# A change to a kernel

A Trainium2 kernel in Tile for eight cores. Each change is traced through the code before it is run; then its result is given, and at the end why.

## The inputs

From the reference program:

~~~python
kernel_name = 'mk_seq_postln_d1_jaxref_r8_9aef4d'
~~~

The reference program's inputs, by name, type and shape, before any split over the cores:

~~~text
L0_attn_x: bfloat16 [2, 2048, 128]
L0_attn_Wq: bfloat16 [128, 512]
L0_attn_Wk: bfloat16 [128, 512]
L0_attn_Wv: bfloat16 [128, 128]
L0_attn_Wb: bfloat16 [128, 4]
L0_attn_Wg: bfloat16 [128, 128]
L0_attn_Wo: bfloat16 [128, 128]
L0_attn_norm_w: bfloat16 [32]
L0_ffn_gate_w: bfloat16 [8, 128]
L0_ffn_w1: bfloat16 [8, 128, 448]
L0_ffn_w2: bfloat16 [8, 448, 128]
L0_ffn_w3: bfloat16 [8, 128, 448]
~~~

## The kernel

This version passes the check below.

~~~python
import numpy as np
import ml_dtypes
import concourse.bass as bass
from concourse import mybir
BF = mybir.dt.bfloat16
F32 = mybir.dt.float32
U32 = mybir.dt.uint32
U16 = mybir.dt.uint16
I32 = mybir.dt.int32
ACT = mybir.ActivationFunctionType
ALU = mybir.AluOpType
AX = mybir.AxisListType
NOSYNC = mybir.DependencyInfo(mybir.DependencyClass.NoSync, mybir.DependencyReason.DATA)
HEADS = ("core_b", "hbm")
N_EXP, F_DIM, CAP = 8, 448, 640.0
LEVELS = (2, 4, 8, 16, 32, 64)
def input_shard_spec():
    return {
        "L0_attn_Wq": (None, HEADS),
        "L0_attn_Wk": (None, HEADS),
        "L0_attn_Wv": (None, HEADS),
        "L0_attn_Wb": (None, HEADS),
        "L0_attn_Wg": (None, HEADS),
    }
def _bf(a):
    return np.ascontiguousarray(a, dtype=np.float32).astype(ml_dtypes.bfloat16)
def _tables():
    i = np.arange(128)
    row, col = i[:, None], i[None, :]
    up_incl = (row <= col).astype(np.float32)
    low1 = ((row == col + 1) & (col % 2 == 0))[:, 0::2]
    up1 = ((row == col - 1) & (col % 2 == 1))[:, 1::2]
    parts = {"up_incl": up_incl, "low1": low1, "up1": up1}
    for n in LEVELS:
        off = (row // n == col // n - 1) & ((col // n) % 2 == 1)
        parts["lv%d" % n] = off.reshape(128, 64 // n, 2, n)[:, :, 1, :].reshape(128, 64)
    parts["t16"] = (row // 16 == col // 16) & (row <= col)
    parts["ones16"] = row // 16 == np.arange(8)[None, :]
    offs, at = {}, 0
    for nm, p in parts.items():
        offs[nm] = (at, at + p.shape[1])
        at += p.shape[1]
    tab = np.concatenate([np.asarray(p, np.float32) for p in parts.values()], axis=1)
    k = np.arange(64)
    kr, kc, mc = k[:, None] // 8, k[:, None] % 8, col // 16
    less = np.stack([(kc < mc) | ((kc == mc) & (kr < r)) for r in range(8)])
    return tab, offs, less
def kernel(tc, ins, outs):
    nc = tc.nc
    x, out = ins["L0_attn_x"], outs[0]
    grp = [list(range(8))]
    pid = nc.sync.partition_id()
    bidx = nc.s_assert_within(pid >> 2, 0, 1)
    tab, coff, less = _tables()
    cdram = nc.inline_tensor(_bf(tab), name="consts_tbl")
    ldram = nc.inline_tensor(_bf(less), name="less_tbl")
    with (
        tc.sbuf_pool(name="per", bufs=1) as per,
        tc.sbuf_pool(name="wrk", bufs=2) as wrk,
        tc.sbuf_pool(name="ffn", bufs=3) as ffn,
    ):
        from contextlib import ExitStack
        pa = ExitStack()
        pF = pa.enter_context(tc.psum_pool(name="pF", bufs=3))
        pP1 = pa.enter_context(tc.psum_pool(name="pP1", bufs=1))
        pQ = pa.enter_context(tc.psum_pool(name="pQ", bufs=2))
        pS = pa.enter_context(tc.psum_pool(name="pS", bufs=1))
        warm = per.tile([128, 2], F32, name="warm")
        nc.vector.memset(warm[:], 0.0)
        nc.scalar.activation(warm[:, 0:1], warm[:, 1:2], ACT.Silu)
        wsrc = per.tile([128, 512], BF, name="wsrc")
        nc.vector.memset(wsrc[:], 0.0)
        wps = pQ.tile([128, 512], F32, name="wps", tag="Q")
        for i in range(9):
            nc.tensor.matmul(wps[:], lhsT=wsrc[:, 0:128], rhs=wsrc[:], start=True, stop=True)
        ident = per.tile([128, 128], BF, name="ident")
        nc.gpsimd.memset(ident[:], 0.0)
        nc.gpsimd.affine_select(ident[:], ident[:], pattern=[[-1, 128]], base=0, channel_multiplier=1, compare_op=ALU.not_equal, fill=1.0)
        xn = per.tile([128, 16, 128], BF, name="xn")
        wqk = per.tile([128, 2, 128], BF, name="wqk")
        wvgb = per.tile([128, 65], BF, name="wvgb")
        con = per.tile([128, tab.shape[1]], BF, name="con")
        nw16 = per.tile([128, 32], BF, name="nw16")
        nc.scalar.dma_start(out=wqk[:, 0, :], in_=ins["L0_attn_Wk"][:, :])
        nc.scalar.dma_start(out=con[:], in_=cdram[:, :])
        nc.gpsimd.dma_start(out=wvgb[:, 0:32], in_=ins["L0_attn_Wv"][:, :])
        nc.gpsimd.dma_start(out=wvgb[:, 32:64], in_=ins["L0_attn_Wg"][:, :])
        nc.gpsimd.dma_start(out=wvgb[:, 64:65], in_=ins["L0_attn_Wb"][:, :])
        nc.gpsimd.dma_start(out=nw16[:], in_=ins["L0_attn_norm_w"][:].unsqueeze(0).to_broadcast([128, 32]))
        for g in range(4):
            nc.sync.dma_start(
                out=xn[:, g * 4:(g + 1) * 4, :],
                in_=x[bass.ds(bidx, 1), g * 512:(g + 1) * 512, :].rearrange("o (c p) f -> p (o c) f", p=128),
            )
            if g == 0:
                nc.sync.dma_start(out=wqk[:, 1, :], in_=ins["L0_attn_Wq"][:, :])
        wo = per.tile([128, 128], BF, name="wo")
        nc.sync.dma_start(out=wo[:], in_=ins["L0_attn_Wo"][:, :])
        gw = per.tile([8, 128], BF, name="gw")
        nc.sync.dma_start(out=gw[:], in_=ins["L0_ffn_gate_w"][:, :])
        xr = per.tile([128, 2, 2, 128], BF, name="xr")
        for h in range(2):
            for b in range(2):
                nc.sync.dma_start(
                    out=xr[:, h, b, :],
                    in_=x[b].rearrange("(h c r t) f -> h r c t f", h=2, c=8, r=8)[h, bass.ds(pid, 1)].rearrange("o c t f -> (o c) t f"),
                )
        sless = per.tile([64, 128], BF, name="sless")
        nc.sync.dma_start(out=sless[:], in_=ldram[bass.ds(pid, 1)].rearrange("o k m -> (o k) m"))
        w1 = per.tile([128, 8, F_DIM], BF, name="w1")
        w3 = per.tile([128, 8, F_DIM], BF, name="w3")
        w2 = per.tile([128, 4, 8, 128], BF, name="w2")
        nc.gpsimd.memset(w2[64:128, :, 3, :], 0.0)
        nc.gpsimd.memset(w2[0:64, :, 4, :], 0.0)
        w2d = ins["L0_ffn_w2"]
        for p in range(4):
            nc.sync.dma_start(out=w1[:, 2 * p:2 * p + 2, :], in_=ins["L0_ffn_w1"][2 * p:2 * p + 2].rearrange("e m f -> m e f"))
            nc.sync.dma_start(out=w3[:, 2 * p:2 * p + 2, :], in_=ins["L0_ffn_w3"][2 * p:2 * p + 2].rearrange("e m f -> m e f"))
            nc.sync.dma_start(out=w2[:, p, 0:3, :], in_=w2d[2 * p, 0:384].rearrange("(j q) m -> q j m", q=128))
            nc.sync.dma_start(out=w2[0:64, p, 3, :], in_=w2d[2 * p, 384:448])
            nc.sync.dma_start(out=w2[64:128, p, 4, :], in_=w2d[2 * p + 1, 0:64])
            nc.sync.dma_start(out=w2[:, p, 5:8, :], in_=w2d[2 * p + 1, 64:448].rearrange("(j q) m -> q j m", q=128))
        w1f = w1[:].rearrange("m e f -> m (e f)")
        w3f = w3[:].rearrange("m e f -> m (e f)")
        def cst(nm):
            a, b = coff[nm]
            return con[:, a:b]
        TU, lvb = [], []
        for g in range(4):
            TU.append(per.tile([128, 2, 512], BF, name="TU%d" % g))
        for s in range(2):
            lvb.append(per.tile([128, 6, 512], BF, name="lvb%d" % s))
        def preset(ap, n, eng):
            eng.tensor_copy(ap.rearrange("p l (c f) -> p (l c) f", f=128), ident[:].unsqueeze(1).to_broadcast([128, n, 128]))
        preset(TU[0][:], 8, nc.vector)
        preset(TU[1][:], 8, nc.vector)
        preset(lvb[0][:], 24, nc.vector)
        preset(lvb[1][:], 24, nc.vector)
        nhalf = per.tile([128, 4], F32, name="nhalf")
        nc.gpsimd.memset(nhalf[:], -0.5)
        ones1 = per.tile([128, 1], BF, name="ones1")
        nc.gpsimd.memset(ones1[:], 1.0)
        nwb = per.tile([128, 32], F32, name="nwb")
        nc.gpsimd.tensor_copy(nwb[:], nw16[:])
        S_ps = pS.tile([128, 32], F32, name="S_ps")
        uO = pS.tile([128, 3, 4, 32], F32, name="uO")
        st = {"S": None, "prev": None}
        G = [dict() for _ in range(4)]
        def front(g):
            d = G[g]
            tp = pF.tile([128, 512], BF, name="tp", tag="F")
            for c in range(4):
                nc.tensor.transpose(tp[:, c * 128:(c + 1) * 128], xn[:, g * 4 + c, :], ident[:])
            xT = wrk.tile([128, 512], BF, name="xT")
            nc.vector.tensor_copy(xT[:], tp[:])
            pkT = pF.tile([128, 512], F32, name="pkT", tag="F")
            nc.tensor.matmul(pkT[:], lhsT=wqk[:, 0, :], rhs=xT[:], start=True, stop=True)
            pv = pF.tile([128, 280], F32, name="pv", tag="F")
            pv4 = pv[:, 0:260].rearrange("p (c f) -> p c f", c=4)
            for c in range(4):
                nc.tensor.matmul(pv4[:, c, :], lhsT=xT[:, c * 128:(c + 1) * 128], rhs=wvgb[:], start=True, stop=True)
            sq = wrk.tile([128, 512], BF, name="sq")
            nc.scalar.activation(sq[:], pkT[:], ACT.Square)
            kT = wrk.tile([128, 512], BF, name="kT")
            nc.scalar.copy(kT[:], pkT[:])
            for c in range(4):
                nc.tensor.matmul(pv[:, 264 + c:265 + c], lhsT=sq[:, c * 128:(c + 1) * 128], rhs=ones1[:], start=True, stop=True)
            bt = wrk.tile([128, 4], F32, name="bt")
            nc.scalar.activation(bt[:], pv4[:, :, 64], ACT.Tanh, scale=0.5)
            w = wrk.tile([128, 4], F32, name="w")
            nc.vector.tensor_scalar(w[:], pv[:, 264:268], 1e-12, None, ALU.add)
            nc.vector.tensor_scalar(bt[:], bt[:], 0.5, 0.5, ALU.mult, ALU.add)
            rec = wrk.tile([128, 4], F32, name="rec")
            nc.vector.reciprocal(rec[:], w[:])
            nd = wrk.tile([128, 4], F32, name="nd")
            nc.vector.scalar_tensor_tensor(nd[:], bt[:], -1.0, rec[:], ALU.mult, ALU.mult)
            pG = pF.tile([128, 4, 128], F32, name="pG", tag="F")
            for c in range(4):
                sl = slice(c * 128, (c + 1) * 128)
                nc.tensor.matmul(pG[:, c, :], lhsT=kT[:, sl], rhs=kT[:, sl], start=True, stop=True)
            Mi = wrk.tile([128, 512], BF, name="Mi", bufs=3)
            nc.vector.tensor_tensor(Mi[:].rearrange("p (c f) -> p c f", c=4), pG[:], nd[:].unsqueeze(2).to_broadcast([128, 4, 128]), ALU.mult)
            d["T"], d["U"] = TU[g][:, 0, :], TU[g][:, 1, :]
            l1 = pF.tile([128, 2, 4, 64], F32, name="l1", tag="F")
            for c in range(4):
                Mc = Mi[:, c * 128:(c + 1) * 128]
                nc.tensor.matmul(l1[:, 1, c, :], lhsT=Mc, rhs=ident[:].rearrange("p (k w) -> p k w", w=2)[:, :, 1], start=True, stop=True)
            for c in range(4):
                Mc = Mi[:, c * 128:(c + 1) * 128]
                nc.tensor.matmul(l1[:, 0, c, :], lhsT=ident[:], rhs=Mc.rearrange("p (k w) -> p k w", w=2)[:, :, 0], start=True, stop=True)
            nc.vector.copy_predicated(
                d["U"].rearrange("p (c k w) -> p c k w", c=4, w=2)[:, :, :, 1],
                cst("up1").bitcast(U16).unsqueeze(1).to_broadcast([128, 4, 64]), l1[:, 1])
            nc.vector.copy_predicated(
                d["T"].rearrange("p (c k w) -> p c k w", c=4, w=2)[:, :, :, 0],
                cst("low1").bitcast(U16).unsqueeze(1).to_broadcast([128, 4, 64]), l1[:, 0])
            d.update(kT=kT, Mi=Mi, xT=xT, pv4=pv4, bt=bt, w=w, nd=nd)
        def front2(g):
            d = G[g]
            kT, xT, pv4, bt, w, nd = (d[k] for k in ("kT", "xT", "pv4", "bt", "w", "nd"))
            y = wrk.tile([128, 4], F32, name="y")
            nc.gpsimd.tensor_tensor(y[:], w[:], nhalf[:], ALU.pow)
            nc.gpsimd.tensor_tensor(y[:], y[:], bt[:], ALU.mult)
            vt = per.tile([128, 4, 32], BF, name="vt%d" % g)
            nc.vector.tensor_tensor(vt[:], pv4[:, :, 0:32], y[:].unsqueeze(2).to_broadcast([128, 4, 32]), ALU.mult)
            sg = wrk.tile([128, 4, 32], F32, name="sg")
            nc.scalar.activation(sg[:], pv4[:, :, 32:64], ACT.Silu)
            pq = pF.tile([128, 512], F32, name="pq", tag="F")
            nc.tensor.matmul(pq[:], lhsT=wqk[:, 1, :], rhs=xT[:], start=True, stop=True)
            qT = per.tile([128, 512], BF, name="qT%d" % g)
            nc.scalar.activation(qT[:], pq[:], ACT.Copy, scale=float(128 ** -0.5))
            pk = pF.tile([128, 4, 128], F32, name="pk", tag="F")
            for c in range(4):
                nc.tensor.matmul(pk[:, c, :], lhsT=xT[:, c * 128:(c + 1) * 128], rhs=wqk[:, 0, :], start=True, stop=True)
            kt = per.tile([128, 4, 128], BF, name="kt%d" % g)
            nc.scalar.copy(kt[:], pk[:])
            kd = per.tile([128, 4, 128], BF, name="kd%d" % g)
            nc.gpsimd.tensor_tensor(kd[:], kt[:], nd[:].unsqueeze(2).to_broadcast([128, 4, 128]), ALU.mult)
            pP = pF.tile([128, 4, 128], F32, name="pP", tag="F")
            for c in range(4):
                sl = slice(c * 128, (c + 1) * 128)
                nc.tensor.matmul(pP[:, c, :], lhsT=kT[:, sl], rhs=qT[:, sl], start=True, stop=True)
            PT = per.tile([128, 4, 128], BF, name="PT%d" % g)
            nc.vector.tensor_tensor(PT[:], pP[:], cst("up_incl").unsqueeze(1).to_broadcast([128, 4, 128]), ALU.mult)
            px = pF.tile([128, 2, 2, 128], F32, name="px", tag="F")
            for q in range(2):
                ca, cb = slice(q * 256, q * 256 + 128), slice(q * 256 + 128, q * 256 + 256)
                nc.tensor.matmul(px[:, 0, q, :], lhsT=kT[:, cb], rhs=kT[:, ca], start=True, stop=True)
                nc.tensor.matmul(px[:, 1, q, :], lhsT=kT[:, ca], rhs=qT[:, cb], start=True, stop=True)
            Mx = per.tile([128, 2, 128], BF, name="Mx%d" % g)
            nc.vector.tensor_tensor(Mx[:], px[:, 0], nd[:].rearrange("p (q w) -> p q w", w=2)[:, :, 1:2].to_broadcast([128, 2, 128]), ALU.mult)
            Px = per.tile([128, 2, 128], BF, name="Px%d" % g)
            nc.scalar.copy(Px[:], px[:, 1])
            gwt = per.tile([128, 4, 32], F32, name="gwt%d" % g)
            nc.gpsimd.tensor_tensor(gwt[:], sg[:], nwb[:].unsqueeze(1).to_broadcast([128, 4, 32]), ALU.mult)
            d.update(kt=kt, kd=kd, vt=vt, qT=qT, PT=PT, gwt=gwt, Mx=Mx, Px=Px)
        def lv_views(g, li):
            d = G[g]
            n = LEVELS[li]
            def ck(ap, w):
                return ap.rearrange("p (c k w n) -> p c k w n", c=4, w=2, n=n)[:, :, :, w, :]
            def fl(ap, w):
                return ap.rearrange("p (k w n) -> p k w n", w=2, n=n)[:, :, w, :]
            return n, d["T"], d["U"], d["Mi"], lvb[g % 2][:, li, :], ck, fl
        def lv_a(g, li):
            n, T, U, Mi, P1, ck, fl = lv_views(g, li)
            p1 = pP1.tile([128, 4, 64], F32, name="p1", tag="P")
            for c in range(4):
                nc.tensor.matmul(p1[:, c, :].rearrange("p (k n) -> p k n", n=n), lhsT=Mi[:, c * 128:(c + 1) * 128], rhs=ck(U, 1)[:, c], start=True, stop=True)
            nc.vector.copy_predicated(
                ck(P1, 1),
                cst("lv%d" % n).bitcast(U16).rearrange("p (k n) -> p k n", n=n).unsqueeze(1).to_broadcast([128, 4, 64 // n, n]),
                p1[:].rearrange("p c (k n) -> p c k n", n=n))
        def lv_b(g, li):
            n, T, U, Mi, P1, ck, fl = lv_views(g, li)
            last = n == 64
            ptu = pQ.tile([128, 2, 256], F32, name="ptu", tag="Q")
            for c in range(4):
                nc.tensor.matmul(ptu[:, 1, c * 64:(c + 1) * 64].rearrange("p (k n) -> p k n", n=n), lhsT=T[:, c * 128:(c + 1) * 128], rhs=ck(P1, 1)[:, c], start=True, stop=True)
            for c in range(0, 4, 2 if last else 1):
                nc.tensor.matmul(ptu[:, 0, c * 64:(c + 1) * 64].rearrange("p (k n) -> p k n", n=n), lhsT=P1[:, c * 128:(c + 1) * 128], rhs=ck(T, 0)[:, c], start=True, stop=True)
            nc.scalar.copy(fl(U, 1), ptu[:, 1, :].rearrange("p (k n) -> p k n", n=n))
            if not last:
                nc.scalar.copy(fl(T, 0), ptu[:, 0, :].rearrange("p (k n) -> p k n", n=n))
            else:
                nc.scalar.copy(T.rearrange("p (c h) -> p c h", h=64)[:, 0::4], ptu[:, 0, :].rearrange("p (c h) -> p c h", h=64)[:, 0::2])
        def invert2(ga, gb):
            lv_a(ga, 0)
            lv_a(gb, 0)
            for li in range(6):
                lv_b(ga, li)
                if li < 5:
                    lv_a(ga, li + 1)
                lv_b(gb, li)
                if li < 5:
                    lv_a(gb, li + 1)
        def wmat(g):
            d = G[g]
            T, U, kd = d["T"], d["U"], d["kd"]
            ux = pQ.tile([128, 2, 2, 128], F32, name="ux", tag="Q")
            for q in range(2):
                nc.tensor.matmul(ux[:, 0, q, :], lhsT=d["Mx"][:, q, :], rhs=U[:, q * 256 + 128:q * 256 + 256], start=True, stop=True)
            p2 = wrk.tile([128, 2, 128], BF, name="p2")
            nc.scalar.copy(p2[:], ux[:, 0])
            for q in range(2):
                nc.tensor.matmul(ux[:, 1, q, :], lhsT=T[:, q * 256:q * 256 + 128], rhs=p2[:, q, :], start=True, stop=True)
            Ux = per.tile([128, 2, 128], BF, name="Ux%d" % g)
            nc.vector.tensor_copy(Ux[:], ux[:, 1])
            pW = pQ.tile([128, 4, 128], F32, name="pW", tag="Q")
            for c in range(4):
                nc.tensor.matmul(pW[:, c, :], lhsT=kd[:, c, :], rhs=U[:, c * 128:(c + 1) * 128], start=True, stop=c % 2 == 0)
                if c % 2:
                    nc.tensor.matmul(pW[:, c, :], lhsT=kd[:, c - 1, :], rhs=Ux[:, c // 2, :], start=False, stop=True)
            nW = per.tile([128, 4, 128], BF, name="nW%d" % g)
            nc.scalar.copy(nW[:], pW[:])
            d.update(nW=nW, Ux=Ux)
        def chain(g):
            d = G[g]
            kt, vt, qT, PT, Px, nW, U, Ux = (d[k] for k in ("kt", "vt", "qT", "PT", "Px", "nW", "U", "Ux"))
            o = 1 + g % 2
            def mm(dst, lhsT, rhs, start=False):
                return nc.tensor.matmul(dst, lhsT=lhsT, rhs=rhs, start=start, stop=True, skip_group_check=True)
            for c in range(4):
                m = mm(uO[:, 0, c, :], U[:, c * 128:(c + 1) * 128], vt[:, c, :], c == 0)
                if c == 0 and st["prev"] is not None:
                    tc.add_manual_dep(m.ins, st["prev"].ins.name, NOSYNC, reason="bank bits")
                if c % 2:
                    mm(uO[:, 0, c, :], Ux[:, c // 2, :], vt[:, c - 1, :])
            for q in range(2):
                a, b = 2 * q, 2 * q + 1
                first, last = g == 0 and q == 0, g == 3 and q == 1
                if not first:
                    for c in (a, b):
                        mm(uO[:, 0, c, :], nW[:, c, :], st["S"][:])
                u = wrk.tile([128, 2, 32], BF, name="u")
                nc.vector.tensor_copy(u[:], uO[:, 0, a:b + 1, :])
                if not last:
                    for c in (a, b):
                        mm(S_ps[:], kt[:, c, :], u[:, c - a, :], first and c == a)
                if not first:
                    for c in (a, b):
                        mm(uO[:, o, c, :], qT[:, c * 128:(c + 1) * 128], st["S"][:])
                mm(uO[:, o, a, :], PT[:, a, :], u[:, 0, :])
                mm(uO[:, o, b, :], Px[:, q, :], u[:, 0, :])
                st["prev"] = mm(uO[:, o, b, :], PT[:, b, :], u[:, 1, :])
                if not last:
                    S = wrk.tile([128, 32], BF, name="S_sb")
                    nc.vector.tensor_copy(S[:], S_ps[:])
                    st["S"] = S
        og = [per.tile([128, 8, 32], BF, name="og%d" % h) for h in range(2)]
        def headnorm(g):
            d = G[g]
            o = 1 + g % 2
            osq = wrk.tile([128, 4, 32], F32, name="osq")
            nc.scalar.activation(osq[:], uO[:, o], ACT.Square)
            oss = wrk.tile([128, 4], F32, name="oss")
            nc.vector.tensor_reduce(oss[:], osq[:], AX.X, ALU.add)
            ors = wrk.tile([128, 4], F32, name="ors")
            nc.vector.tensor_scalar(oss[:], oss[:], 1.0 / 32, 1e-5, ALU.mult, ALU.add)
            nc.gpsimd.tensor_tensor(ors[:], oss[:], nhalf[:], ALU.pow)
            t = wrk.tile([128, 4, 32], F32, name="ogt")
            nc.vector.tensor_tensor(t[:], uO[:, o], d["gwt"][:], ALU.mult)
            nc.vector.tensor_tensor(og[g // 2][:, (g % 2) * 4:(g % 2) * 4 + 4, :], t[:], ors[:].unsqueeze(2).to_broadcast([128, 4, 32]), ALU.mult)
        rec = []
        def a2a(h):
            rg = per.tile([128, 8, 32], BF, name="rg%d" % h)
            with tc.collective(replica_groups=grp, shared_outs=[rg[:]], sems=1) as cc:
                (s,) = cc.sems
                inc = cc.remote_dma_broadcast_einops(rg[:], og[h][:], remote_sem=s, rearrange="R (S t) c d -> S (c t) R d")
                cc.wait_inc(s, inc, acquire=[rg[:]])
            rec.append(rg)
        front(0)
        front(1)
        front2(0)
        invert2(0, 1)
        front2(1)
        preset(TU[2][:], 8, nc.gpsimd)
        preset(TU[3][:], 8, nc.gpsimd)
        front(2)
        front(3)
        wmat(0)
        chain(0)
        wmat(1)
        chain(1)
        headnorm(0)
        headnorm(1)
        a2a(0)
        front2(2)
        front2(3)
        invert2(2, 3)
        wmat(2)
        chain(2)
        headnorm(2)
        wmat(3)
        chain(3)
        headnorm(3)
        a2a(1)
        gT = per.tile([128, 8], BF, name="gT")
        tpg = pF.tile([128, 8], BF, name="tpg", tag="F")
        nc.tensor.transpose(tpg[:], gw[:], ident[0:8, 0:8])
        nc.vector.tensor_copy(gT[:], tpg[:])
        iot = per.tile([128, 8], F32, name="iot")
        nc.gpsimd.iota(iot[:], [[1, 8]], base=0, channel_multiplier=0, allow_small_or_imprecise_dtypes=True)
        ones64 = per.tile([64, 128], BF, name="ones64")
        nc.gpsimd.memset(ones64[:], 1.0)
        allts = []
        def ln_stats(src, nm):
            sts = wrk.tile([128, 2, 6], F32, name="lst")
            mv = wrk.tile([128, 2, 2], F32, name="lmv")
            rs = wrk.tile([128, 2], F32, name="lrs")
            for b in range(2):
                nc.vector.bn_stats(sts[:, b, :], src[:, b, :])
            for b in range(2):
                nc.vector.bn_aggr(mv[:, b, :], sts[:, b, :])
            ve = wrk.tile([128, 2], F32, name="lve")
            nc.vector.tensor_scalar(ve[:], mv[:, :, 1], 1e-5, None, ALU.add)
            nc.gpsimd.tensor_tensor(rs[:], ve[:], nhalf[:, 0:2], ALU.pow)
            return mv, rs
        def pre(h, pool, tag):
            rg = rec[h]
            tpo = pool.tile([128, 256], BF, name="tpo", tag=tag)
            for b in range(2):
                nc.tensor.transpose(tpo[:, b * 128:(b + 1) * 128], rg[:, b * 4:(b + 1) * 4, :].rearrange("p r d -> p (r d)"), ident[:])
            oT = wrk.tile([128, 256], BF, name="oT")
            nc.vector.tensor_copy(oT[:], tpo[:])
            pY = pool.tile([128, 2, 128], F32, name="pY", tag=tag)
            for b in range(2):
                nc.tensor.matmul(pY[:, b, :], lhsT=oT[:, b * 128:(b + 1) * 128], rhs=wo[:], start=True, stop=True)
            z = wrk.tile([128, 2, 128], F32, name="z")
            nc.vector.tensor_tensor(z[:], pY[:], xr[:, h], ALU.add)
            mv, rs = ln_stats(z, "a")
            x1b = per.tile([128, 2, 128], BF, name="x1b%d" % h)
            x1 = per.tile([128, 2, 128], F32, name="x1_%d" % h)
            for b in range(2):
                nc.vector.tensor_scalar(x1b[:, b, :], z[:, b, :], mv[:, b, 0:1], rs[:, b:b + 1], ALU.subtract, ALU.mult)
            tpx = pool.tile([128, 256], BF, name="tpx", tag=tag)
            for b in range(2):
                nc.tensor.transpose(tpx[:, b * 128:(b + 1) * 128], x1b[:, b, :], ident[:])
            x1T = per.tile([128, 256], BF, name="x1T%d" % h)
            nc.vector.tensor_copy(x1T[:], tpx[:])
            return (x1, x1b), x1T
        def router(h, x1T, pool, tag):
            pl = pool.tile([128, 2, 8], F32, name="pl", tag=tag)
            for b in range(2):
                nc.tensor.matmul(pl[:, b, :], lhsT=x1T[:, b * 128:(b + 1) * 128], rhs=gT[:], start=True, stop=True)
            lg = wrk.tile([128, 2, 8], F32, name="lg")
            nc.vector.tensor_copy(lg[:], pl[:])
            top = wrk.tile([128, 2, 8], F32, name="top")
            tix = wrk.tile([128, 2, 8], U32, name="tix")
            for b in range(2):
                nc.vector.max(top[:, b, :], lg[:, b, :])
                nc.vector.max_index(tix[:, b, :], top[:, b, :], lg[:, b, :])
            tif = wrk.tile([128, 2, 8], F32, name="tif")
            nc.vector.tensor_copy(tif[:], tix[:])
            mk = wrk.tile([128, 2, 8], F32, name="mk")
            mk2 = wrk.tile([128, 2, 8], F32, name="mk2")
            iob = iot[:].unsqueeze(1).to_broadcast([128, 2, 8])
            nc.vector.tensor_tensor(mk[:], iob, tif[:, :, 0:1].to_broadcast([128, 2, 8]), ALU.is_equal)
            nc.vector.tensor_tensor(mk2[:], iob, tif[:, :, 1:2].to_broadcast([128, 2, 8]), ALU.is_equal)
            mkb = wrk.tile([128, 16], BF, name="mkb")
            nc.vector.tensor_tensor(mkb[:], mk[:].rearrange("p b e -> p (b e)"), mk2[:].rearrange("p b e -> p (b e)"), ALU.add)
            ptt = pool.tile([8, 16], F32, name="ptt", tag=tag)
            nc.tensor.matmul(ptt[:], lhsT=cst("ones16"), rhs=mkb[:], start=True, stop=True)
            tot = wrk.tile([8, 16], BF, name="tot")
            nc.vector.tensor_copy(tot[:], ptt[:])
            allt = per.tile([64, 16], BF, name="allt%d" % h)
            with tc.collective(replica_groups=grp, shared_outs=[allt[:]], sems=1) as cc:
                (s,) = cc.sems
                inc = cc.remote_dma_broadcast_einops(allt[:], tot[:], remote_sem=s, repeat="R p f -> S (R p) f")
                cc.wait_inc(s, inc, acquire=[allt[:]])
            allts.append(allt)
            nc.vector.tensor_tensor(lg[:], lg[:], top[:, :, 0:1].to_broadcast([128, 2, 8]), ALU.subtract)
            ex = wrk.tile([128, 2, 8], F32, name="ex")
            th = wrk.tile([128, 2, 8], F32, name="th")
            nc.scalar.activation(th[:], lg[:], ACT.Tanh, scale=0.5)
            nc.vector.tensor_scalar(ex[:], th[:], -1.0, 1.0, ALU.mult, ALU.add)
            nc.vector.reciprocal(ex[:], ex[:])
            nc.vector.scalar_tensor_tensor(ex[:], th[:], 1.0, ex[:], ALU.add, ALU.mult)
            den = wrk.tile([128, 2], F32, name="den")
            nc.vector.tensor_reduce(den[:], ex[:], AX.X, ALU.add)
            nc.vector.reciprocal(den[:], den[:])
            nc.vector.tensor_tensor(ex[:], ex[:], mkb[:].rearrange("p (b e) -> p b e", b=2), ALU.mult)
            nc.vector.tensor_tensor(ex[:], ex[:], den[:].unsqueeze(2).to_broadcast([128, 2, 8]), ALU.mult)
            pc = pool.tile([128, 16], F32, name="pc", tag=tag)
            nc.tensor.matmul(pc[:], lhsT=cst("t16"), rhs=mkb[:], start=True, stop=False)
            for i in range(h):
                nc.tensor.matmul(pc[:], lhsT=ones64[:], rhs=allts[i][:], start=False, stop=False)
            nc.tensor.matmul(pc[:], lhsT=sless[:], rhs=allt[:], start=False, stop=True)
            kp = wrk.tile([128, 16], F32, name="kp")
            nc.vector.tensor_scalar(kp[:], pc[:], CAP, None, ALU.is_le)
            pe = per.tile([128, 2, 8], F32, name="pe%d" % h)
            nc.vector.tensor_tensor(pe[:], ex[:], kp[:].rearrange("p (b e) -> p b e", b=2), ALU.mult)
            return pe
        def experts(h, x1, x1T, gate, bank, pyp):
            acc, res = x1
            py = None
            for i in range(14):
                pool, tag = bank(i)
                h1 = pool.tile([128, 2, 256], F32, name="h1", tag=tag)
                for a in range(2):
                    t = 2 * i + a
                    nc.tensor.matmul(h1[:, a, :], lhsT=w1f[:, t * 128:(t + 1) * 128], rhs=x1T[:], start=True, stop=True)
                sl = ffn.tile([128, 2, 256], BF, name="sl")
                nc.scalar.activation(sl[:], h1[:], ACT.Silu)
                pool, tag = bank(i + 1)
                h3 = pool.tile([128, 2, 256], F32, name="h3", tag=tag)
                for a in range(2):
                    t = 2 * i + a
                    nc.tensor.matmul(h3[:, a, :], lhsT=w3f[:, t * 128:(t + 1) * 128], rhs=x1T[:], start=True, stop=True)
                ac = ffn.tile([128, 2, 256], BF, name="ac")
                nc.vector.tensor_tensor(ac[:], h3[:], sl[:], ALU.mult)
                for a in range(2):
                    t = 2 * i + a
                    p, j = t // 7, t % 7
                    if j == 0:
                        py = pyp.tile([128, 2, 2, 128], F32, name="py")
                    for slot in ([j] if j < 3 else [3, 4] if j == 3 else [j + 1]):
                        e = slot // 4
                        for b in range(2):
                            nc.tensor.matmul(
                                py[:, e, b, :], lhsT=ac[:, a, b * 128:(b + 1) * 128], rhs=w2[:, p, slot, :],
                                start=j == 0 and b == 0, stop=slot in (3, 7), skip_group_check=True)
                    if j == 6:
                        pe = gate()
                        for e in range(2):
                            k = 2 * p + e
                            if p == 3:
                                for b in range(2):
                                    nc.vector.scalar_tensor_tensor(acc[:, b, :], py[:, e, b, :], pe[:, b, k:k + 1], acc[:, b, :], ALU.mult, ALU.add)
                            else:
                                gy = ffn.tile([128, 2, 128], F32, name="gy")
                                for b in range(2):
                                    nc.scalar.activation(gy[:, b, :], py[:, e, b, :], ACT.Copy, scale=pe[:, b, k:k + 1])
                                nc.gpsimd.tensor_tensor(acc[:], gy[:], (res if k == 0 else acc)[:], ALU.add)
        def finish(h, x1):
            mv, rs = ln_stats(x1, "b")
            fin = per.tile([128, 2, 128], BF, name="fin%d" % h)
            for b in range(2):
                nc.vector.tensor_scalar(fin[:, b, :], x1[:, b, :], mv[:, b, 0:1], rs[:, b:b + 1], ALU.subtract, ALU.mult)
            buf = nc.dram_tensor("gath%d" % h, [2, 8, 8, 16, 128], BF)
            with tc.collective(replica_groups=grp, shared_outs=[buf[:]], sems=1) as cc:
                (s,) = cc.sems
                inc = 0
                for b in range(2):
                    inc += cc.remote_dma_broadcast_einops(buf[b], fin[:, b, :], remote_sem=s, repeat="R (c t) f -> S c R t f", sizes={"c": 8, "t": 16})
                cc.wait_inc(s, inc, acquire=[buf[:]])
            nc.sync.dma_start(
                out=out[:, h * 1024:(h + 1) * 1024, :].rearrange("b (x y) f -> b x (y f)", x=16),
                in_=buf.rearrange("b c r t f -> b (c r t f)").rearrange("b (x y) -> b x y", x=16),
            )
        x1_0, x1T_0 = pre(0, pF, "F")
        pe0 = router(0, x1T_0, pF, "F")
        pa.close()
        with (
            tc.psum_pool(name="ph", bufs=5, reuse_waits="tile") as ph,
            tc.psum_pool(name="py", bufs=1, reuse_waits="tile") as pyp,
            tc.psum_pool(name="pm", bufs=2, reuse_waits="tile") as pm,
        ):
            x1_1, x1T_1 = pre(1, pm, "m")
            pe1 = router(1, x1T_1, pm, "m")
            experts(0, x1_0, x1T_0, lambda: pe0, lambda i: (ph, "h"), pyp)
            finish(0, x1_0[0])
            experts(1, x1_1, x1T_1, lambda: pe1, lambda i: (ph, "h"), pyp)
            finish(1, x1_1[0])
~~~

## The check

Each version is built for the chip and then run in the instruction-level simulator with its race detector on. The run must end, and the outputs must be finite and agree with the reference within bounds. A version can fail by a data race, a semaphore race, a deadlock, NaN or inf, wrong values, a read of memory that it has not written, or a refusal by the build. The simulator fills memory that was never written with NaN and refuses most reads of bytes that still belong to an earlier tile. Tile gives a tile its slot at its first write; tiles of one tag take their slots in the order in which the code first writes them, while other ready work may be reordered; a deadlock over slots is found when the kernel is built.

## Change 1, to the kernel above

~~~diff
--- before.py
+++ after.py
@@ -61,8 +61,8 @@
     ):
         from contextlib import ExitStack
         pa = ExitStack()
-        pF = pa.enter_context(tc.psum_pool(name="pF", bufs=3))
-        pP1 = pa.enter_context(tc.psum_pool(name="pP1", bufs=1))
+        pF = pa.enter_context(tc.psum_pool(name="pF", bufs=2))
+        pP1 = pa.enter_context(tc.psum_pool(name="pP1", bufs=2))
         pQ = pa.enter_context(tc.psum_pool(name="pQ", bufs=2))
         pS = pa.enter_context(tc.psum_pool(name="pS", bufs=1))
         warm = per.tile([128, 2], F32, name="warm")
@@ -151,34 +151,37 @@
             tp = pF.tile([128, 512], BF, name="tp", tag="F")
             for c in range(4):
                 nc.tensor.transpose(tp[:, c * 128:(c + 1) * 128], xn[:, g * 4 + c, :], ident[:])
-            xT = wrk.tile([128, 512], BF, name="xT")
+            xT = per.tile([128, 512], BF, name="xT%d" % g)
             nc.vector.tensor_copy(xT[:], tp[:])
             pkT = pF.tile([128, 512], F32, name="pkT", tag="F")
             nc.tensor.matmul(pkT[:], lhsT=wqk[:, 0, :], rhs=xT[:], start=True, stop=True)
+            sq = wrk.tile([128, 512], BF, name="sq")
+            nc.scalar.activation(sq[:], pkT[:], ACT.Square)
+            kT = per.tile([128, 512], BF, name="kT%d" % g)
+            nc.scalar.copy(kT[:], pkT[:])
             pv = pF.tile([128, 280], F32, name="pv", tag="F")
             pv4 = pv[:, 0:260].rearrange("p (c f) -> p c f", c=4)
             for c in range(4):
                 nc.tensor.matmul(pv4[:, c, :], lhsT=xT[:, c * 128:(c + 1) * 128], rhs=wvgb[:], start=True, stop=True)
-            sq = wrk.tile([128, 512], BF, name="sq")
-            nc.scalar.activation(sq[:], pkT[:], ACT.Square)
-            kT = wrk.tile([128, 512], BF, name="kT")
-            nc.scalar.copy(kT[:], pkT[:])
             for c in range(4):
                 nc.tensor.matmul(pv[:, 264 + c:265 + c], lhsT=sq[:, c * 128:(c + 1) * 128], rhs=ones1[:], start=True, stop=True)
-            bt = wrk.tile([128, 4], F32, name="bt")
+            pvs = per.tile([128, 280], F32, name="pvs%d" % g)
+            nc.scalar.copy(pvs[:, 0:268], pv[:, 0:268])
+            pv4 = pvs[:, 0:260].rearrange("p (c f) -> p c f", c=4)
+            bt = per.tile([128, 4], F32, name="bt%d" % g)
             nc.scalar.activation(bt[:], pv4[:, :, 64], ACT.Tanh, scale=0.5)
-            w = wrk.tile([128, 4], F32, name="w")
-            nc.vector.tensor_scalar(w[:], pv[:, 264:268], 1e-12, None, ALU.add)
-            nc.vector.tensor_scalar(bt[:], bt[:], 0.5, 0.5, ALU.mult, ALU.add)
+            w = per.tile([128, 4], F32, name="wss%d" % g)
+            nc.vector.tensor_scalar(w[:], pvs[:, 264:268], 1e-12, None, ALU.add)
             rec = wrk.tile([128, 4], F32, name="rec")
             nc.vector.reciprocal(rec[:], w[:])
-            nd = wrk.tile([128, 4], F32, name="nd")
+            nc.vector.tensor_scalar(bt[:], bt[:], 0.5, 0.5, ALU.mult, ALU.add)
+            nd = per.tile([128, 4], F32, name="nd%d" % g)
             nc.vector.scalar_tensor_tensor(nd[:], bt[:], -1.0, rec[:], ALU.mult, ALU.mult)
             pG = pF.tile([128, 4, 128], F32, name="pG", tag="F")
             for c in range(4):
                 sl = slice(c * 128, (c + 1) * 128)
                 nc.tensor.matmul(pG[:, c, :], lhsT=kT[:, sl], rhs=kT[:, sl], start=True, stop=True)
-            Mi = wrk.tile([128, 512], BF, name="Mi", bufs=3)
+            Mi = per.tile([128, 512], BF, name="Mi%d" % g)
             nc.vector.tensor_tensor(Mi[:].rearrange("p (c f) -> p c f", c=4), pG[:], nd[:].unsqueeze(2).to_broadcast([128, 4, 128]), ALU.mult)
             d["T"], d["U"] = TU[g][:, 0, :], TU[g][:, 1, :]
             l1 = pF.tile([128, 2, 4, 64], F32, name="l1", tag="F")
@@ -202,7 +205,7 @@
             nc.gpsimd.tensor_tensor(y[:], w[:], nhalf[:], ALU.pow)
             nc.gpsimd.tensor_tensor(y[:], y[:], bt[:], ALU.mult)
             vt = per.tile([128, 4, 32], BF, name="vt%d" % g)
-            nc.vector.tensor_tensor(vt[:], pv4[:, :, 0:32], y[:].unsqueeze(2).to_broadcast([128, 4, 32]), ALU.mult)
+            nc.gpsimd.tensor_tensor(vt[:], pv4[:, :, 0:32], y[:].unsqueeze(2).to_broadcast([128, 4, 32]), ALU.mult)
             sg = wrk.tile([128, 4, 32], F32, name="sg")
             nc.scalar.activation(sg[:], pv4[:, :, 32:64], ACT.Silu)
             pq = pF.tile([128, 512], F32, name="pq", tag="F")
@@ -261,19 +264,16 @@
                 nc.tensor.matmul(ptu[:, 0, c * 64:(c + 1) * 64].rearrange("p (k n) -> p k n", n=n), lhsT=P1[:, c * 128:(c + 1) * 128], rhs=ck(T, 0)[:, c], start=True, stop=True)
             nc.scalar.copy(fl(U, 1), ptu[:, 1, :].rearrange("p (k n) -> p k n", n=n))
             if not last:
-                nc.scalar.copy(fl(T, 0), ptu[:, 0, :].rearrange("p (k n) -> p k n", n=n))
+                (nc.vector.tensor_copy if (g + li) % 4 == 0 else nc.scalar.copy)(fl(T, 0), ptu[:, 0, :].rearrange("p (k n) -> p k n", n=n))
             else:
                 nc.scalar.copy(T.rearrange("p (c h) -> p c h", h=64)[:, 0::4], ptu[:, 0, :].rearrange("p (c h) -> p c h", h=64)[:, 0::2])
-        def invert2(ga, gb):
-            lv_a(ga, 0)
-            lv_a(gb, 0)
-            for li in range(6):
-                lv_b(ga, li)
-                if li < 5:
-                    lv_a(ga, li + 1)
-                lv_b(gb, li)
-                if li < 5:
-                    lv_a(gb, li + 1)
+        def invert():
+            seq = [(g, li) for li in range(6) for g in range(4)]
+            for i in range(len(seq) + 2):
+                if i < len(seq):
+                    lv_a(*seq[i])
+                if i >= 2:
+                    lv_b(*seq[i - 2])
         def wmat(g):
             d = G[g]
             T, U, kd = d["T"], d["U"], d["kd"]
@@ -349,32 +349,19 @@
                 inc = cc.remote_dma_broadcast_einops(rg[:], og[h][:], remote_sem=s, rearrange="R (S t) c d -> S (c t) R d")
                 cc.wait_inc(s, inc, acquire=[rg[:]])
             rec.append(rg)
-        front(0)
-        front(1)
-        front2(0)
-        invert2(0, 1)
-        front2(1)
         preset(TU[2][:], 8, nc.gpsimd)
         preset(TU[3][:], 8, nc.gpsimd)
-        front(2)
-        front(3)
-        wmat(0)
-        chain(0)
-        wmat(1)
-        chain(1)
-        headnorm(0)
-        headnorm(1)
-        a2a(0)
-        front2(2)
-        front2(3)
-        invert2(2, 3)
-        wmat(2)
-        chain(2)
-        headnorm(2)
-        wmat(3)
-        chain(3)
-        headnorm(3)
-        a2a(1)
+        for g in range(4):
+            front(g)
+        invert()
+        for g in range(4):
+            front2(g)
+        for g in range(4):
+            wmat(g)
+            chain(g)
+            headnorm(g)
+            if g % 2:
+                a2a(g // 2)
         gT = per.tile([128, 8], BF, name="gT")
         tpg = pF.tile([128, 8], BF, name="tpg", tag="F")
         nc.tensor.transpose(tpg[:], gw[:], ident[0:8, 0:8])
~~~

### Trace

1. Hunks in order.
 - Pools: `pF` goes from 3 to 2 slots, `pP1` from 1 to 2. `pQ` and `pS` are unchanged.
 - `front`: `xT`, `kT`, `bt`, `w`, `nd`, `Mi` become one `per` tile per group. `sq` and `kT` are written before `pv`. A new tile `pvs` receives `pv[:, 0:268]`, and `pv4` then points into `pvs`.
 - `front2`: `vt` is computed on GpSimd.
 - `lv_b`: some T copies move to VectorE.
 - `invert2` is replaced by `invert`, which interleaves four groups. `lvb` keeps two buffers, indexed `g % 2`.
 - Driver: all fronts, then `invert`, then all `front2`, then wmat/chain/headnorm, with `a2a` after odd groups. The presets of TU[2] and TU[3] come first.

2. PSUM banks. Before: 3 + 1 + 2 plus two `pS` tiles, `S_ps` and `uO` (3·4·32·4 = 1536 bytes, one bank), which makes 8. After: 2 + 2 + 2 + 2 = 8. The Trainium skill gives 8 banks of 2 KiB per partition, so the space fits.

3. Can two `pF` slots deadlock? For g = 0: tp takes s0, pkT takes s1. pv needs s0, which is free once `nc.vector.tensor_copy(xT[:], tp[:])` has run. pG needs s1, whose readers are the Square and the `kT` copy; both are now written before pv. l1 needs s0, whose readers must be done with pv: the only one left is `nc.scalar.copy(pvs[:, 0:268], pv[:, 0:268])`, as `pv4` has been rebound. It depends on `sq`, which depends on pkT, and on nothing later. g = 1 starts with tp in s1 after `Mi` has read pG. No tile waits on a later one, so no cycle forms. `front2` uses pq, pk, pP, px one after another, each evacuated at once.

4. What does the new copy read? `pv` is [128, 280] fp32. Its writers are:
 - `pv4[:, c, :]`, c = 0..3, 65 columns each: columns 0:65, 65:130, 130:195, 195:260.
 - `pv[:, 264 + c:265 + c]`: columns 264, 265, 266, 267.
 Together these are 0:260 and 264:268. The copy reads 0:268. Columns 260, 261, 262, 263 have no writer under this tile, for any g. In the passing code the readers were `pv4[:, :, 64]`, `pv[:, 264:268]`, `pv4[:, :, 0:32]` and `pv4[:, :, 32:64]`, none of which touch 260:264.

5. Could those bytes hold something legal? Columns 260:264 are bytes 1040 to 1055 of the bank. For g = 0, pv follows tp in s0; tp is 512 bf16, bytes 0 to 1023, so bytes 1040 to 1055 have not been written by tp either: they hold the NaN fill. For g = 1 the slots run tp s1, pkT s0, pv s1. In s1 the last full occupant was pG of g = 0 (2048 bytes), so 1040 to 1055 are bytes of an earlier tile. Does a matmul with `start=True` write them? The Trainium skill's PSUM page says first_mm clears written-bits over the bank, not data, so no value is put there. The read is therefore of unwritten or stale bytes in every group.

6. Are the copied values used? `pvs` columns 260:264 have no reader: `pv4` stops at 260 and `w` reads 264:268. So the NaN would not reach an output, and the fault lies in the read itself, which the check refuses by its own terms.

7. GpSimd operand for `vt`: `pv4` there comes from `d`, stored after the rebind, hence SBUF `pvs`. `y` is in `wrk`. No PSUM operand reaches GpSimd, and the product is legal.

8. VectorE copy in `lv_b`: ptu is 2·256·4 = 2048 bytes, one bank, read by ScalarE for half 1 and by VectorE for half 0. The skill's PSUM page makes two readers on one bank and quadrant a collision. Tile orders any same-bank pair of two engines within a tensor, so these reads are serialised.

9. `invert`: seq[0..3] = (0,0), (1,0), (2,0), (3,0); seq[4] = (0,1).
 - i = 0: lv_a(0,0) writes `lvb[0][:, 0]`.
 - i = 1: lv_a(1,0) writes `lvb[1][:, 0]`.
 - i = 2: lv_a(2,0) writes `lvb[2 % 2][:, 0]` = `lvb[0][:, 0]`, then lv_b(0,0) reads that same slice.
 Is it the same set of positions? `copy_predicated` uses the same `lv2` mask and the same `ck(P1, 1)` view, so group 0's products are replaced by group 2's before group 0 uses them.
 - i = 3: likewise lv_a(3,0) before lv_b(1,0).
 - i = 4: lv_a(0,1) goes to slice 1; lv_b(2,0) reads slice 0 with group 2's data, which is right.
 - Middle, i = 10: lv_a(2,2) before lv_b(0,2), again wrong.
 - Last, i = 24 and 25: lv_b(2,5) and lv_b(3,5), right.
 Dependencies follow program order, so this is no race: groups 0 and 1 get finite but wrong off-diagonal blocks on every schedule.

10. Other places. lv_a(0,1) at i = 4 reads U written by lv_b(0,0) at i = 2, which is in order. `p1` in two slots is freed by its own predicated copy. Presets of TU[2] and TU[3] are written before `front(2)` by GpSimd and read after. `preset` of lvb stands earlier. `gwt`, `kd`, `Mx` are written in `front2`, before `wmat`. `a2a(0)` follows headnorm(1), and og[0] is filled by g = 0 and 1. `uO` plane o = 1 + g % 2 is read by headnorm(g) before chain(g + 2) rewrites it.
 Growth in `per` is about 4·(1024 + 1024 + 1120 + 1024) bytes, far below the limit beside weights of some 22 KiB.

11. Weighing. Two faults stand on every schedule: the read of pv columns 260:264 in `front(0)`, and the overwritten `lvb` slices in `invert`. The first is met in the first group's front, before any inversion level, and stops the run there. The wrong values would appear only at the comparison with the reference. The forecast is a refused read of unwritten PSUM, with wrong values behind it.

Verdict before the run: it reads memory that it has not written, or goes out of bounds (chance of passing: 2 in 100).

### Result

The version read memory that it had not written, or went out of bounds.

~~~text
concourse.bass_interp.WorkerFailure: Worker process crashed during simulation: 1 (exit code 1), 2 (exit code 1), 3 (exit code 1), 4 (exit code 1), 5 (exit code 1), 6 (exit code 1), 7 (exit code 1), 8 (exit code 1)
Worker 1 raised RuntimeError: Attempt to read data for psum tensor pv_235 (id: 6) accessed memory that's partially uninitialized
(The other workers' errors are in this exception's `raised`, and on stderr.)
~~~

## Trying a fix

Steps 4 and 5 found it: worker 1's psum tensor pv_235 (id: 6) is likely `pv` of `front(0)`, partially uninitialized at columns 260:264 inside the read of `pv[:, 0:268]`. The copy must skip them; step 9's overwritten `lvb` slices need one buffer per group.

~~~diff
--- before.py
+++ after.py
@@ -129,5 +129,5 @@
         for g in range(4):
             TU.append(per.tile([128, 2, 512], BF, name="TU%d" % g))
-        for s in range(2):
+        for s in range(4):
             lvb.append(per.tile([128, 6, 512], BF, name="lvb%d" % s))
         def preset(ap, n, eng):
@@ -137,4 +137,6 @@
         preset(lvb[0][:], 24, nc.vector)
         preset(lvb[1][:], 24, nc.vector)
+        preset(lvb[2][:], 24, nc.gpsimd)
+        preset(lvb[3][:], 24, nc.gpsimd)
         nhalf = per.tile([128, 4], F32, name="nhalf")
         nc.gpsimd.memset(nhalf[:], -0.5)
@@ -167,5 +169,6 @@
                 nc.tensor.matmul(pv[:, 264 + c:265 + c], lhsT=sq[:, c * 128:(c + 1) * 128], rhs=ones1[:], start=True, stop=True)
             pvs = per.tile([128, 280], F32, name="pvs%d" % g)
-            nc.scalar.copy(pvs[:, 0:268], pv[:, 0:268])
+            nc.scalar.copy(pvs[:, 0:260], pv[:, 0:260])
+            nc.scalar.copy(pvs[:, 264:268], pv[:, 264:268])
             pv4 = pvs[:, 0:260].rearrange("p (c f) -> p c f", c=4)
             bt = per.tile([128, 4], F32, name="bt%d" % g)
@@ -245,5 +248,5 @@
             def fl(ap, w):
                 return ap.rearrange("p (k w n) -> p k w n", w=2, n=n)[:, :, w, :]
-            return n, d["T"], d["U"], d["Mi"], lvb[g % 2][:, li, :], ck, fl
+            return n, d["T"], d["U"], d["Mi"], lvb[g][:, li, :], ck, fl
         def lv_a(g, li):
             n, T, U, Mi, P1, ck, fl = lv_views(g, li)
~~~

Both copies now read only columns that matmuls wrote, and nothing reads `pvs[:, 260:264]`. Each group's `lv_b` finds its own products, with identity preset around them. The two added buffers take 2·6·512·2 = 12288 bytes per partition, which fits SBUF; PSUM stays at 8 banks. The second copy still precedes `pG` and `l1`, so the two `pF` slots recycle as before. What remains is a fault later in the run that the early stop hid; none shows in the code. Chance of passing: 88 in 100.

The patched version passed the check.

The run confirms that the two copies and the four `lvb` buffers together pass. It does not show whether the two copies alone would have passed, and the patched version was not run on a chip. The `lvb` patch cures wrong values; the copy patch drops reads that nothing used. The four-group interleave stays, for one more ScalarE copy per group, two more GpSimd presets and 12288 bytes per partition. "must skip them" is too strong: sums written at columns 260 to 263 would close the gap too, and `lv_b(*seq[i - 2])` placed before `lv_a(*seq[i])` would serve two buffers.

## Why change 1 failed

The deciding rule is the stated check, which refuses a read of unwritten memory, whether or not its value is used. The passing kernel had the same gap but read only `pv4` slices and `pv[:, 264:268]`. For this fault only the checker objects, as the stray values have no reader.

The second fault has another rule: dependencies follow program order, so a buffer rewritten before its reader stands in the code gives that reader the new data. `invert2` held two groups at a time, one per buffer.

The trace in hindsight. Step 4 decided it by listing every writer of `pv` against the copied range; steps 5 and 6, which also hold, added that the matmuls supply no values there and that the copied gap is never used.

The result settles that the simulator refuses such a copy even though its extra columns have no reader. Step 9's second fault was never run alone: the simulation stopped before the comparison, and the patched version mends both at once. Its wrong values rest on the trace of `seq`, which the code bears out.

To carry over. When several narrow reads of a PSUM tile are merged into one wide copy, list the columns written under that tile and check that they cover the copied range without a gap, even where the gap is never used afterwards.
